# A change to a kernel

A Trainium2 kernel in raw Bass. Each change is traced through the code before it is run; then its result is given, and at the end why.

## The inputs

From the reference program:

~~~python
kernel_name = 'mk_decoder_postln_d1_seqx_r8_8b29e0'
~~~

The reference program's inputs, by name, type and shape:

~~~text
x: float32 [4, 256, 256]
itok_BxS_13_99985: int32 [4, 256]
ctx_2048: float32 [4, 256, 256]
L0_attn_Wq: float32 [256, 256]
L0_attn_bq: float32 [256]
L0_attn_Wk: float32 [256, 64]
L0_attn_bk: float32 [64]
L0_attn_Wv: float32 [256, 64]
L0_attn_bv: float32 [64]
L0_attn_Wo: float32 [256, 256]
L0_attn_bo: float32 [256]
L0_ffn_W_up: float32 [256, 256]
L0_ffn_W_down: float32 [256, 256]
L0_ffn_W_gate: float32 [8, 256]
L0_ffn_W_expert: float32 [256, 256]
~~~

## The kernel

This version passes the check below. Parts that the changes do not touch are left out, as marked.

~~~python
from contextlib import ExitStack
import numpy as np
import concourse.bass as bass
from concourse import mybir
F32 = mybir.dt.float32
F32R = mybir.dt.float32r
BF16 = mybir.dt.bfloat16
I32 = mybir.dt.int32
ALU = mybir.AluOpType
ACT = mybir.ActivationFunctionType
AX = mybir.AxisListType
P = 128
B, S, D = 4, 256, 256
NT = S // P
ND = D // P
H, G = 16, 4
R = H // G
HD = D // H
KVW = G * HD
E = 4
VOCAB = 12500
TPE = VOCAB // E
NG = 8
EPS = 1e-5
MASK = -4.0e9
SCALE = float(HD) ** -0.5
QPARTS = (0, 0, 0, 1, 1, 2)
KPARTS = (0, 1, 2, 0, 1, 0)
NPART = len(QPARTS)
KQ = NPART * HD
HB = P // HD
NQB = H // HB
UNITS = 3
VW = 2 * HD
def steps():
    yield "xsplit", 0, 0
    for b in (0, 1):
        yield from (("project", b, 0), ("project", b, 1), ("split", b, 0), ("project", b, 2),
                    ("split", b, 1), ("low", b, 0), ("xsplit", b + 1, 0), ("split", b, 2), ("low", b, 1),
                    ("project", b, 3), ("low", b, 2))
    yield from (("max", 0, u) for u in range(UNITS * G))
    yield "maxrow", 0, 0
    for b in range(B + 2):
        o, p, m, n = b - 2, b - 1, b + 1, b + 2
        between = (
            (("heads", p, 0), ("project", n, 0), ("heads", p, 1)),
            (("x2t", o, 0), ("project", n, 1), ("split", n, 0), ("x2t", o, 1)),
            (("attnt", p, 0), ("attnt", p, 1), ("low", n, 0), ("split", n, 1), ("up", o, 0)),
            (("wo", p, 0), ("wo", p, 1), ("low", n, 1)),
            (("gate", o, 0), ("norm1", p, 0), ("norm1", p, 1), ("gate", o, 1)),
            (("x1t", p, 0), ("mix", o, 0), ("x1t", p, 1), ("mix", o, 1), ("project", n, 2)),
            (("expert", p, 0), ("ffn", o, 0)),
            (("expert", p, 1), ("ffn", o, 1), ("split", n, 2)),
            (("down", p, 0), ("norm3", o, 0), ("expert", p, 2)),
# ... lines 55 to 65 left out
SHARED = 3
SHARED_USES = {"project": 1, "maxrow": 1, "pv": 1, "heads": 1, "attnt": 1, "wo": 1, "x1t": 1, "expert": 1, "x2t": 1,
               "up": 1, "gate": 1, "ffn": 1}
def shared_use():
    n, first = 0, {}
    for s in steps():
        first[s] = n
        n += SHARED_USES.get(s[0], 0)
    return first
def decoder_layer(nc, a):
    first_use = shared_use()
    with ExitStack() as ctx:
        def sb(name, shape, dt=F32):
            return ctx.enter_context(nc.sbuf_tensor(name, shape, dt))
        def bank(name, shape):
            return ctx.enter_context(nc.psum_tensor(name, shape, F32))
        def sem(name):
            return ctx.enter_context(nc.semaphore(name))
# ... lines 84 to 100 left out
        w_gx_hi, w_gx_lo = sb("w_gx_hi", [P, ND, D + NG], F32R), sb("w_gx_lo", [P, ND, D + NG], F32R)
        w_dn = sb("w_dn", [P, ND, D])
        half_power = sb("half_power", [P, NT])
        tok = sb("tok", [P, B * S], I32)
        route = sb("route", [P, E, B * S], BF16)
        x_bo = sb("x_bo", [P, B * NT, D])
        xt = sb("xt", [P, ND, 2, S])
        xt_hi, xt_lo = sb("xt_hi", [P, ND, 2, S], F32R), sb("xt_lo", [P, ND, 2, S], F32R)
        rc, rs = sb("rc", [P, 2, S]), sb("rs", [P, 2, S])
        qk_rot, qk_rest = sb("qk_rot", [P, 3, S]), sb("qk_rest", [P, 3, S])
        qk_parts = sb("qk_parts", [P, 3, 3, S], BF16)
        q_st = sb("q_st", [KQ + 1, 2, H, S], BF16)
        k_st = sb("k_st", [KQ + 1, 3, G, S], BF16)
        v_st = sb("v_st", [P, 2, NT, G, VW])
# ... lines 115 to 125 left out
        x1, x2 = sb("x1", [P, NT, D]), sb("x2", [P, NT, D])
        x1t_hi, x1t_lo = sb("x1t_hi", [P, ND, S], F32R), sb("x1t_lo", [P, ND, S], F32R)
        x2t_hi, x2t_lo = sb("x2t_hi", [P, ND, S], F32R), sb("x2t_lo", [P, ND, S], F32R)
        th, sq = sb("th", [P, 2, ND, S]), sb("sq", [P, 2, ND, S])
        hid = sb("hid", [P, 2, ND, S])
        up_t = sb("up_t", [P, ND, S])
        top = sb("top", [P, NT, 8])
        gd, ge, gs, gr, gw, gt = (sb(n, [P, NT]) for n in ("gd", "ge", "gs", "gr", "gw", "gt"))
        moe, moe_x = sb("moe", [P, NT, D]), sb("moe_x", [P, NT, D])
# ... lines 135 to 141 left out
        names = ("w_qk_hi w_qk_lo xt_hi xt_lo w_ex_hi w_ex_lo w_ffn_hi w_ffn_lo consts pool_consts route_ge route_mid "
                 "route_done x_bo_done proj_mm v_mm rope_cos rope_sin rot_done hi_part rest_done mid_part parts_done "
                 "max_mm max_red mxt_mm score_mm exp_done masked_done pv_mm heads_mm "
                 "rden_done attn_mm wo_mm x1_done x1t_mm x1t_hi_done "
                 "gate_mm tanh_done sqr_done hid_done down_mm  x2_done x2t_mm x2t_hi_done up_mm "
                 "gx_mm top_done gdiff_done gexp_done gsum_done grec_done gw_done moe_x_done ffn_mm "
                 "y_done").split()
        s = {n: sem(n) for n in names}
        z_done, stats_done, mv_done, veps_done, rstd_done = (
            [sem(f"{n}{k}") for k in range(3)] for n in ("z_done", "stats_done", "mv_done", "veps_done", "rstd_done"))
        moved = [sem(f"moved{i}") for i in range(3)]
        mx_moved = [sem(f"mx_moved{i}") for i in range(2)]
        stored = [sem(f"stored{i}") for i in range(2)]
        shared_read = [sem(f"shared_read{i}") for i in range(SHARED)]
        MOVED = 16 * NPART
        def take_shared(pe, step, k=0):
            n = first_use[step] + k
            if n >= SHARED:
                pe.wait_ge(shared_read[n % SHARED], n // SHARED)
            return shared[n % SHARED]
        def shared_of(step, k=0):
            n = first_use[step] + k
            return shared[n % SHARED], shared_read[n % SHARED], n // SHARED + 1
        def wait_shared(eng, step, k=0):
            _, read, value = shared_of(step, k)
            eng.wait_ge(read, value)
        def three_pass(pe, out, w_hi, w_lo, m_hi, m_lo):
            n = len(w_hi)
            for k in range(n):
                pe.matmul(out, w_hi[k], m_hi[k], start=(k == 0), stop=False)
                pe.matmul(out, w_hi[k], m_lo[k], start=False, stop=False)
                last = pe.matmul(out, w_lo[k], m_hi[k], start=False, stop=(k == n - 1))
            return last
        block = ctx.enter_context(nc.Block())
        @block.sync
        def _(sp):
            def load(dst, src, signal):
                sp.dma_start(dst, src).then_inc(signal, 16)
            w_qk_view = a["w_qk"].rearrange("(k p) n -> p k n", p=P)
            load(w_qk[:, :, 0:P], w_qk_view[:, :, 0:P], ld["w_k"])
            xt_view = a["x_t"].rearrange("(k p) (b s) -> p k b s", p=P, b=B)
            load(xt[:, :, 0, :], xt_view[:, :, 0, :], ld_xt[0])
            load(w_qk[:, :, P:5 * P], w_qk_view[:, :, P:5 * P], ld["w_q"])
            load(cos[:, :], a["cos"], ld["tabs"])
            load(sin[:, :], a["sin"], ld["tabs"])
            load(rope_k[:, :], a["rope_k"], ld["tabs"])
            load(b_qk[:, :], a["b_qk"], ld["tabs"])
            load(w_v[:, :, :], a["w_v"].rearrange("(k p) n -> p k n", p=P), ld["w_v"])
            load(bv_all[:, :, :], a["b_v"].rearrange("(o t n) -> o t n", o=1, t=1).to_broadcast([P, NT, KVW]),
                 ld["w_v"])
            load(xt[:, :, 1, :], xt_view[:, :, 1, :], ld_xt[1])
            load(causal[:, :, :], a["causal"].rearrange("p (r k) -> p r k", r=R), ld["mask"])
            load(ident_bf[:, :], a["ident_bf"], ld["mask"])
            load(ident[:, :], a["ident"], ld["mask"])
            load(tok[:, :], a["tok"].rearrange("b s -> (b s)").rearrange("(o n) -> o n", o=1)
                 .to_broadcast([P, B * S]), ld["tok"])
            load(w_ex[:, :, :, :], a["w_ex"].rearrange("(k p) (e f) -> p k e f", p=P, e=E), ld["w_ex"])
            load(x_bo[:, :, :], a["x"].rearrange("(t p) d -> p t d", p=P), ld["x"])
            load(bo_all[:, :], a["b_o"].rearrange("(o n) -> o n", o=1).to_broadcast([P, D]), ld["x"])
            load(w_o[:, :, :], a["w_o"].rearrange("(k p) n -> p k n", p=P), ld["w_o"])
            load(w_up[:, :, :], a["w_up"].rearrange("(k p) n -> p k n", p=P), ld["w_ffn"])
            load(w_gx[:, :, :], a["w_gx"].rearrange("(k p) n -> p k n", p=P), ld["w_ffn"])
            load(w_dn[:, :, :], a["w_dn"].rearrange("(k p) n -> p k n", p=P), ld["w_ffn"])
            for step in steps():
                name, b, i = step
                c = b % 2
                if name == "project" and i == 3 and b + 2 < B:
                    sp.wait_ge(s["v_mm"], b + 1)
                    sp.wait_ge(s["xt_lo"], b + 1)
                    load(xt[:, :, c, :], xt_view[:, :, b + 2, :], ld_xt[b + 2])
                elif name == "low":
                    sp.wait_ge(s["parts_done"], 3 * b + i + 1)
                    read = (UNITS * G * (b - 2), UNITS * G * (b - 2) + UNITS * G // 2, UNITS * G * (b - 1))[i]
                    if b >= (3, 2, 2)[i]:
                        sp.wait_ge(s["score_mm"], read)
                    for n in range(NPART):
                        rows = slice(n * HD, (n + 1) * HD)
                        if i:
                            dst = q_st[rows, c, HB * (i - 1):HB * i, :]
                            src = qk_parts[:, i, QPARTS[n], :]
                        else:
                            dst = k_st[rows, b % 3, :, :]
                            src = qk_parts[0:KVW, i, KPARTS[n], :]
                        sp.dma_start(dst, src).then_inc(moved[i], 16)
                elif name == "maxrow":
                    wait_shared(sp, step)
                    sp.dma_start(q_st[KQ:KQ + 1, c, :, :], neg_mx[:, c, :]).then_inc(mx_moved[c], 16)
                elif name == "norm3":
                    sp.wait_ge(s["y_done"], NT * b + i + 1)
                    t = NT * b + i
                    sp.dma_start(a["out"][t * P:(t + 1) * P, :], y_out[:, c, i, :]).then_inc(stored[c], 16)
            sp.wait_ge(stored[0], 16 * NT * 2)
            sp.wait_ge(stored[1], 16 * NT * 2)
        @block.tensor
        def _(pe):
            for step in steps():
# ... lines 238 to 262 left out
                elif name == "max":
                    g, u = divmod(i, UNITS)
                    if i == 0:
                        pe.wait_ge(moved[0], MOVED * (b + 1))
                        pe.wait_ge(moved[1], MOVED * (b + 1))
                        pe.wait_ge(ld["mask"], 48)
                    if i == UNITS * G // 2:
                        pe.wait_ge(moved[2], MOVED * (b + 1))
                    n = UNITS * G * b + i
                    if n >= 2:
                        pe.wait_ge(s["max_red"], n - 1)
# ... lines 274 to 307 left out
                elif name == "pv":
                    ps = take_shared(pe, step)
                    wait_shared(pe, ("project", b, 3))
                    pe.wait_ge(s["exp_done"], UNITS * G * (b + 1))
                    pe.wait_ge(s["masked_done"], 2 * G * (b + 1))
# ... lines 313 to 348 left out
                elif name == "expert":
                    ps = take_shared(pe, step)
                    pe.wait_ge(s["w_ex_lo"], 1)
                    for t in range(NT):
                        wait_shared(pe, ("x1t", b, t))
                    for m in range(ND):
                        cols = slice(m * P, (m + 1) * P)
                        last = three_pass(pe, ps[:, m * S:(m + 1) * S],
# ... lines 357 to 359 left out
                                          [x1t_lo[:, k, :] for k in range(ND)])
                    last.then_inc(s["gate_mm"], 1)
                elif name == "down":
                    n = E * b + i
                    pe.wait_ge(s["hid_done"], n + 1)
                    if i == 0 and b:
                        pe.wait_ge(z_done[1], b)
                    for t in range(NT):
                        for k in range(ND):
                            last = pe.matmul(down_ps[:, t, :], hid[:, n % 2, k, t * P:(t + 1) * P],
                                             w_ex[:, k, i, :], start=(i == 0 and k == 0 and t == 0),
                                             stop=(i == E - 1 and k == ND - 1), skip_group_check=True)
                    last.then_inc(s["down_mm"], 1)
                elif name == "up":
                    ps = take_shared(pe, step)
                    pe.wait_ge(s["w_ffn_lo"], 2)
                    for t in range(NT):
                        wait_shared(pe, ("x2t", b, t))
                    for m in range(ND):
                        cols = slice(m * P, (m + 1) * P)
                        last = three_pass(pe, ps[:, m * S:(m + 1) * S],
# ... lines 381 to 383 left out
                                          [x2t_lo[:, k, :] for k in range(ND)])
                    last.then_inc(s["up_mm"], 1)
                elif name == "gate":
                    ps = take_shared(pe, step)
                    tt = slice(i * P, (i + 1) * P)
                    three_pass(pe, ps[:, 0:D + NG],
                               [x2t_hi[:, k, tt] for k in range(ND)], [x2t_lo[:, k, tt] for k in range(ND)],
                               [w_gx_hi[:, k, :] for k in range(ND)], [w_gx_lo[:, k, :] for k in range(ND)],
                               ).then_inc(s["gx_mm"], 1)
                elif name == "ffn":
                    ps = take_shared(pe, step)
                    wait_shared(pe, ("up", b, 0))
                    for k in range(ND):
                        last = pe.matmul(ps[:, 0:D], up_t[:, k, i * P:(i + 1) * P], w_dn[:, k, :],
# ... lines 398 to 400 left out
        def _(act):
            for n, cols in enumerate((slice(0, P), slice(P, 5 * P))):
                act.wait_ge(ld[("w_k", "w_q")[n]], 16)
                act.activation(w_qk_hi[:, :, cols], w_qk[:, :, cols], ACT.Copy).then_inc(s["w_qk_hi"], 1)
            def ffn_highs():
                act.wait_ge(ld["w_ffn"], 48)
                for w, hi in ((w_up, w_up_hi), (w_gx, w_gx_hi)):
                    act.activation(hi[:, :, :], w[:, :, :], ACT.Copy).then_inc(s["w_ffn_hi"], 1)
            def expert_highs():
                act.wait_ge(ld["w_ex"], 16)
                act.activation(w_ex_hi[:, :, :, :], w_ex[:, :, :, :], ACT.Copy).then_inc(s["w_ex_hi"], 1)
            for step in steps():
                name, b, i = step
# ... lines 414 to 420 left out
                       .then_inc(s["exp_done"], 1)
                elif name == "project" and i < 3:
                    act.wait_ge(s["rot_done"], 3 * b + i + 1)
                    if b:
                        act.wait_ge(moved[i], MOVED * b)
                    rows = slice(0, P if i else KVW)
                    act.activation(qk_parts[rows, i, 0, :], qk_rot[rows, i, :], ACT.Copy)\
                       .then_inc(s["hi_part"], 1)
                elif name == "split":
                    rows = slice(0, P if i else KVW)
                    act.wait_ge(s["rest_done"], 3 * b + i + 1)
                    act.activation(qk_parts[rows, i, 1, :], qk_rest[rows, i, :], ACT.Copy)\
                       .then_inc(s["mid_part"], 1)
                elif name == "maxrow":
                    ps, read, _ = shared_of(step)
                    act.wait_ge(s["mxt_mm"], b + 1)
                    if b >= 2:
                        act.wait_ge(mx_moved[c], 16 * (b // 2))
                    act.activation(neg_mx[:, c, :], ps[0:H, 0:S], ACT.Copy, scale=-1.0).then_inc(read, 1)
                    if b == 0:
                        expert_highs()
                        ffn_highs()
                elif name == "pv":
                    n = NT * b + i
                    ps, read, _ = shared_of(step)
                    act.wait_ge(s["pv_mm"], n + 1)
                    if b:
                        act.wait_ge(s["heads_mm"], n - NT + 1)
                    act.activation(heads_t[:, i, :], ps[:, :], ACT.Copy).then_inc(read, 1)
                elif name == "attnt":
                    n = NT * b + i
# ... lines 452 to 455 left out
                    act.activation(attn_t[:, i, :, :], ps[:, 0:D].rearrange("p (k q) -> p k q", k=ND),
                                   ACT.Copy).then_inc(read, 1)
                elif name in ("x1t", "x2t"):
                    ps, _, _ = shared_of(step)
                    act.wait_ge(s[name + "_mm"], NT * b + i + 1)
                    if b and name == "x1t":
                        act.wait_ge(s["gate_mm"], E * b)
                    if b and name == "x2t":
                        act.wait_ge(s["gx_mm"], NT * b)
                    hi = x1t_hi if name == "x1t" else x2t_hi
                    act.activation(hi[:, :, i * P:(i + 1) * P], ps[:, 0:D].rearrange("p (k q) -> p k q", k=ND),
                                   ACT.Copy).then_inc(s[name + "_hi_done"], 1)
                elif name == "expert":
                    n = E * b + i
                    ps, read, _ = shared_of(step)
                    act.wait_ge(s["gate_mm"], n + 1)
                    if n >= 2:
                        act.wait_ge(s["hid_done"], n - 1)
                    g = ps[:, :].rearrange("p (m q) -> p m q", m=ND)
                    act.activation(th[:, n % 2, :, :], g, ACT.Tanh, scale=0.5).then_inc(s["tanh_done"], 1)
                    act.activation(sq[:, n % 2, :, :], g, ACT.Square).then_inc(read, 1)
                elif name == "up":
                    ps, read, _ = shared_of(step)
                    act.wait_ge(s["up_mm"], b + 1)
                    if b:
                        act.wait_ge(s["ffn_mm"], NT * b)
                    act.activation(up_t[:, :, :], ps[:, :].rearrange("p (m q) -> p m q", m=ND),
                                   ACT.Relu).then_inc(read, 1)
                elif name == "gate":
                    n = NT * b + i
                    act.wait_ge(s["gdiff_done"], n + 1)
                    if b:
                        act.wait_ge(s["gw_done"], n - NT + 1)
                    act.activation(ge[:, i:i + 1], gd[:, i:i + 1], ACT.Exp).then_inc(s["gexp_done"], 1)
                elif name == "mix":
                    n = NT * b + i
                    ps, read, _ = shared_of(("gate", b, i))
                    act.wait_ge(s["gw_done"], n + 1)
                    if b:
                        act.wait_ge(s["moe_x_done"], n - NT + 1)
                    act.activation(moe[:, i, :], ps[:, 0:D], ACT.Copy, scale=gw[:, i:i + 1]).then_inc(read, 1)
        @block.vector
        def _(dve):
            dve.memset(v_st[:, :, :, :, :], 1.0).then_inc(s["consts"], 1)
            def moments(k, b, t):
                n = NT * b + t + 1
                dve.bn_stats(stats[:, k, t, :], z[:, k, t, :]).then_inc(stats_done[k], 1)
                dve.wait_ge(stats_done[k], n)
                if b:
                    dve.wait_ge(rstd_done[k], n - NT)
                dve.bn_aggr(mv[:, k, t, :], stats[:, k, t, :]).then_inc(mv_done[k], 1)
            def normalise(k, b, t, out, signal):
                dve.wait_ge(rstd_done[k], NT * b + t + 1)
                dve.tensor_scalar(out, z[:, k, t, :], mv[:, k, t, 0:1], rstd[:, k, t:t + 1],
                                  ALU.subtract, ALU.mult).then_inc(signal, 1)
            for step in steps():
                name, b, i = step
# ... lines 513 to 527 left out
                elif name == "project":
# ... lines 529 to 536 left out
                    if i in (1, 2):
                        dve.scalar_tensor_tensor(out=rc[:, n % 2, :], in0=ps[:, 0:S],
                                                 scalar=b_qk[:, 2 * i - 1:2 * i], in1=cos[:, :],
                                                 op0=ALU.add, op1=ALU.mult).then_inc(s["rope_cos"], 1)
                        dve.scalar_tensor_tensor(out=rs[:, n % 2, :], in0=ps[:, S:2 * S],
                                                 scalar=b_qk[:, 2 * i:2 * i + 1], in1=sin[:, :],
                                                 op0=ALU.add, op1=ALU.mult).then_inc(read, 1)
                    elif i == 0:
                        dve.scalar_tensor_tensor(out=rc[0:KVW, n % 2, :], in0=ps[0:KVW, 0:S],
                                                 scalar=b_qk[0:KVW, 0:1], in1=rope_k[0:KVW, :],
                                                 op0=ALU.add, op1=ALU.mult).then_inc(s["rope_cos"], 1)
                        dve.scalar_tensor_tensor(out=rs[0:KVW, n % 2, :], in0=ps[KVW:P, 0:S],
                                                 scalar=b_qk[KVW:P, 0:1], in1=rope_k[KVW:P, :],
                                                 op0=ALU.add, op1=ALU.mult).then_inc(read, 1)
                    if i < 3:
                        dve.wait_ge(s["rope_cos"], n + 1)
                        dve.wait_ge(shared_of(step)[1], shared_of(step)[2])
                        if b:
                            dve.wait_ge(s["rest_done"], 3 * b + i - 2)
                            dve.wait_ge(s["hi_part"], 3 * b + i - 2)
                        dve.tensor_tensor(qk_rot[rows, i, :], rc[rows, n % 2, :], rs[rows, n % 2, :],
                                          ALU.add).then_inc(s["rot_done"], 1)
                    else:
                        dve.wait_ge(s["v_mm"], b + 1)
# ... lines 561 to 565 left out
                        dve.tensor_tensor(v_st[:, c, :, :, 0:HD],
                                          ps[:, 0:NT * KVW].rearrange("p (t g d) -> p t g d", t=NT, g=G),
                                          bv_all[:, :, :].rearrange("p t (g d) -> p t g d", g=G),
                                          ALU.add).then_inc(read, 1)
                elif name == "split":
                    rows = slice(0, P if i else KVW)
                    dve.wait_ge(s["hi_part"], 3 * b + i + 1)
                    if b:
                        dve.wait_ge(s["parts_done"], 3 * b + i - 2)
                        dve.wait_ge(s["mid_part"], 3 * b + i - 2)
                    dve.tensor_tensor(qk_rest[rows, i, :], qk_rot[rows, i, :], qk_parts[rows, i, 0, :],
                                      ALU.subtract).then_inc(s["rest_done"], 1)
                elif name == "low":
                    rows = slice(0, P if i else KVW)
                    dve.wait_ge(s["mid_part"], 3 * b + i + 1)
                    dve.tensor_tensor(qk_parts[rows, i, 2, :], qk_rest[rows, i, :], qk_parts[rows, i, 1, :],
                                      ALU.subtract).then_inc(s["parts_done"], 1)
                elif name == "max":
                    if b >= 2 and i == 0:
# ... lines 585 to 589 left out
                    dve.tensor_reduce(mx[:, c, int(u > 0), h:h + nh],
                                      max_ps[n % 2][:, :].rearrange("p (h k) -> p h k", h=nh),
                                      AX.X, ALU.max).then_inc(s["max_red"], 1)
                elif name == "maxrow" and b == 0:
                    dve.wait_ge(s["w_ex_hi"], 1)
                    dve.tensor_tensor(w_ex_lo[:, :, :, :], w_ex[:, :, :, :], w_ex_hi[:, :, :, :].bitcast(F32),
                                      ALU.subtract).then_inc(s["w_ex_lo"], 1)
                    dve.wait_ge(ld["tok"], 16)
                    dve.tensor_scalar(route[:, 0, :], tok[:, :], float(TPE), 0.5, ALU.is_lt, ALU.mult)\
                       .then_inc(s["route_ge"], 1)
                    for e in range(1, E):
                        dve.tensor_scalar(route[:, e, :], tok[:, :], float(e * TPE), 0.5, ALU.is_ge,
                                          ALU.mult).then_inc(s["route_ge"], 1)
                    dve.wait_ge(s["route_ge"], E)
                    for e in range(1, E - 1):
                        dve.tensor_tensor(route[:, e, :], route[:, e, :], route[:, e + 1, :],
                                          ALU.subtract).then_inc(s["route_done"], 1)
                        dve.wait_ge(s["route_done"], e)
                elif name == "maxrow" and b == 1:
                    dve.wait_ge(s["w_ffn_hi"], 2)
                    for w, hi, lo in ((w_up, w_up_hi, w_up_lo), (w_gx, w_gx_hi, w_gx_lo)):
                        dve.tensor_tensor(lo[:, :, :], w[:, :, :], hi[:, :, :].bitcast(F32),
                                          ALU.subtract).then_inc(s["w_ffn_lo"], 1)
                elif name == "heads":
                    n = NT * b + i
# ... lines 615 to 621 left out
                    dve.tensor_tensor(attn[:, i, :].rearrange("p (g r d) -> p r g d", r=R, g=G),
                                      view[:, :, :, 0:HD],
                                      rden[:, i, :, :].unsqueeze(3).to_broadcast([P, R, G, HD]),
                                      ALU.mult).then_inc(read, 1)
                elif name == "wo":
                    n = NT * b + i
# ... lines 628 to 630 left out
                    if b:
                        dve.wait_ge(s["x1_done"], n - NT + 1)
                    dve.tensor_tensor(z[:, 0, i, :], ps[:, 0:D], x_bo[:, n, :], ALU.add).then_inc(read, 1)
                    dve.wait_ge(read, value)
                    moments(0, b, i)
# ... lines 636 to 646 left out
                                      hi[:, :, i * P:(i + 1) * P].bitcast(F32), ALU.subtract).then_inc(read, 1)
                elif name == "expert":
                    n = E * b + i
                    dve.wait_ge(s["tanh_done"], n + 1)
                    dve.wait_ge(s["sqr_done"], n + 1)
                    if n >= 2:
                        dve.wait_ge(s["down_mm"], n - 1)
                    dve.scalar_tensor_tensor(out=hid[:, n % 2, :, :].rearrange("p k q -> p (k q)"),
                                             in0=th[:, n % 2, :, :].rearrange("p k q -> p (k q)"), scalar=1.0,
                                             in1=sq[:, n % 2, :, :].rearrange("p k q -> p (k q)"),
                                             op0=ALU.add, op1=ALU.mult).then_inc(s["hid_done"], 1)
                elif name == "down" and i == E - 1:
                    dve.wait_ge(s["down_mm"], E * (b + 1))
                    dve.wait_ge(s["x1_done"], NT * (b + 1))
                    if b:
                        dve.wait_ge(s["x2_done"], NT * b)
                    dve.tensor_tensor(z[:, 1, :, :], down_ps[:, :, :], x1[:, :, :], ALU.add).then_inc(z_done[1], 1)
                    dve.wait_ge(z_done[1], b + 1)
                    for t in range(NT):
                        moments(1, b, t)
                elif name == "norm2":
                    n = NT * b + i
                    if b:
                        dve.wait_ge(s["x2t_mm"], n - NT + 1)
                        dve.wait_ge(s["moe_x_done"], n - NT + 1)
                    normalise(1, b, i, x2[:, i, :], s["x2_done"])
                elif name == "gate":
# ... lines 674 to 681 left out
                elif name == "mix":
                    n = NT * b + i
                    j = slice(i, i + 1)
                    dve.wait_ge(s["gexp_done"], n + 1)
                    dve.tensor_scalar(gs[:, j], ge[:, j], 1.0, None, ALU.add).then_inc(s["gsum_done"], 1)
                    dve.wait_ge(s["gsum_done"], n + 1)
                    dve.reciprocal(gr[:, j], gs[:, j]).then_inc(s["grec_done"], 1)
                    dve.wait_ge(s["grec_done"], n + 1)
                    if b:
                        wait_shared(dve, ("gate", b - 1, i))
                    dve.scalar_tensor_tensor(out=gw[:, j], in0=ge[:, j], scalar=gr[:, j], in1=gr[:, j],
                                             op0=ALU.mult, op1=ALU.add).then_inc(s["gw_done"], 1)
                elif name == "ffn":
                    n = NT * b + i
                    ps, read, value = shared_of(step)
                    dve.wait_ge(s["ffn_mm"], n + 1)
                    dve.wait_ge(s["moe_x_done"], n + 1)
                    if b:
                        dve.wait_ge(s["y_done"], n - NT + 1)
                    dve.tensor_tensor(z[:, 2, i, :], ps[:, 0:D], moe_x[:, i, :], ALU.add).then_inc(read, 1)
                    dve.wait_ge(read, value)
                    moments(2, b, i)
# ... lines 704 to 708 left out
        def _(pool):
            pool.memset(k_st[KQ:KQ + 1, :, :, :], 1.0).then_inc(s["pool_consts"], 1)
            pool.wait_ge(s["pool_consts"], 1)
            pool.memset(half_power[:, :], -0.5).then_inc(s["pool_consts"], 1)
            pool.wait_ge(s["pool_consts"], 2)
            def power(k, b, t):
                n = NT * b + t + 1
                pool.wait_ge(mv_done[k], n)
                pool.tensor_scalar(veps[:, k, t:t + 1], mv[:, k, t, 1:2], EPS, None, ALU.add)\
                    .then_inc(veps_done[k], 1)
                pool.wait_ge(veps_done[k], n)
                if b:
                    pool.wait_ge(s[("x1_done", "x2_done", "y_done")[k]], n - NT)
                pool.tensor_tensor(rstd[:, k, t:t + 1], veps[:, k, t:t + 1], half_power[:, t:t + 1], ALU.pow)\
                    .then_inc(rstd_done[k], 1)
            for step in steps():
                name, b, i = step
                if name == "maxrow":
                    pool.wait_ge(ld["x"], 32)
                    for t in range(NT):
                        last = pool.tensor_tensor(x_bo[:, NT * b + t, :], x_bo[:, NT * b + t, :], bo_all[:, :],
                                                  ALU.add)
                    last.then_inc(s["x_bo_done"], 1)
                elif name == "probs":
                    if i % UNITS != 1:
                        pool.wait_ge(s["exp_done"], UNITS * G * b + i + 1)
                        block_p = probs[:, i, :].rearrange("p (h q) -> p h q", h=R)
                        pool.affine_select(out=block_p, in_=block_p, compare_op=ALU.is_ge, fill=0.0, base=0,
                                           pattern=[[0, R], [1, P]], channel_multiplier=-1)\
                            .then_inc(s["masked_done"], 1)
                elif name == "wo":
                    power(0, b, i)
                elif name == "expert":
                    n = E * b + i
                    if n == 0:
                        pool.wait_ge(s["route_ge"], E)
                        pool.wait_ge(s["route_done"], E - 2)
                    wait_shared(pool, step)
                    for k in range(ND):
                        last = pool.tensor_tensor(sq[:, n % 2, k, :], sq[:, n % 2, k, :],
                                                  route[:, i, b * S:(b + 1) * S], ALU.mult)
                    last.then_inc(s["sqr_done"], 1)
                elif name == "down" and i == E - 1:
                    for t in range(NT):
                        power(1, b, t)
                elif name == "mix":
                    n = NT * b + i
                    wait_shared(pool, ("gate", b, i))
                    pool.wait_ge(s["x2_done"], n + 1)
                    if b:
                        wait_shared(pool, ("ffn", b - 1, i))
                    pool.tensor_tensor(moe_x[:, i, :], moe[:, i, :], x2[:, i, :], ALU.add)\
                        .then_inc(s["moe_x_done"], 1)
                elif name == "ffn":
                    power(2, b, i)
def rope_tables():
    inv = (1.0 / np.float32(1000000.0) ** (np.arange(0, HD, 2, dtype=np.float32) / np.float32(HD))).astype(np.float32)
    ang = np.arange(S, dtype=np.float32)[None, :] * inv[:, None]
    cos = np.concatenate([np.cos(ang), np.cos(ang)]).astype(np.float32)
    sin = np.concatenate([-np.sin(ang), np.sin(ang)]).astype(np.float32)
    k = np.concatenate([np.repeat(cos, G, 0), np.repeat(sin, G, 0)])
    return np.repeat(cos, HB, 0), np.repeat(sin, HB, 0), k
def by_dim(w, heads):
    w = w.reshape(w.shape[0], heads, HD)
    both = w, np.concatenate([w[:, :, HD // 2:], w[:, :, :HD // 2]], -1)
    return [v.transpose(0, 2, 1).reshape(w.shape[0], -1) for v in both]
def qk_columns(wq, wk):
    blocks = by_dim(wk, G)
    for i in range(NQB):
        blocks += by_dim(wq[:, i * P:(i + 1) * P], HB)
    return np.concatenate(blocks, 1)
def kernel(x, itok_BxS_13_99985, ctx_2048, L0_attn_Wq, L0_attn_bq, L0_attn_Wk, L0_attn_bk, L0_attn_Wv,
# ... lines 781 to 784 left out
    x, tok, ctx = (np.asarray(v) for v in (x, itok_BxS_13_99985, ctx_2048))
    wq, bq, wk, bk, wv, bv, wo, bo = (np.asarray(v) for v in (
        L0_attn_Wq, L0_attn_bq, L0_attn_Wk, L0_attn_bk, L0_attn_Wv, L0_attn_bv, L0_attn_Wo, L0_attn_bo))
# ... lines 788 to 791 left out
    arrays = {
# ... lines 793 to 805 left out
        "causal": np.tile(mask, (1, R)).astype(ml_dtypes.bfloat16),
# ... lines 807 to 809 left out
    a = {k[3:]: nc.dram_tensor(k, v.shape, mybir.dt.from_np(v.dtype), kind="ExternalInput").ap()
         for k, v in arrays.items()}
    a["out"] = nc.dram_tensor("out", (B * S, D), F32, kind="ExternalOutput").ap()
# ... lines 813 to 816 left out
~~~

## The check

Each version is built for the chip and then run in the instruction-level simulator with its race detector on. The run must end, and the outputs must be finite and agree with the reference within bounds. A version can fail by a data race, a semaphore race, a deadlock, NaN or inf, wrong values, a read of memory that it has not written, or a refusal by the build. The simulator fills memory that was never written with NaN and refuses most reads of bytes that still belong to an earlier tile.

## Change 1, to the kernel above

~~~diff
--- before.py
+++ after.py
@@ -37,7 +37,7 @@
     for b in (0, 1):
         yield from (("project", b, 0), ("project", b, 1), ("split", b, 0), ("project", b, 2),
                     ("split", b, 1), ("low", b, 0), ("xsplit", b + 1, 0), ("split", b, 2), ("low", b, 1),
-                    ("project", b, 3), ("low", b, 2))
+                    ("project", b, 3), ("low", b, 2), ("weights", b, 0))
     yield from (("max", 0, u) for u in range(UNITS * G))
     yield "maxrow", 0, 0
     for b in range(B + 2):
@@ -45,10 +45,10 @@
         between = (
             (("heads", p, 0), ("project", n, 0), ("heads", p, 1)),
             (("x2t", o, 0), ("project", n, 1), ("split", n, 0), ("x2t", o, 1)),
-            (("attnt", p, 0), ("attnt", p, 1), ("low", n, 0), ("split", n, 1), ("up", o, 0)),
-            (("wo", p, 0), ("wo", p, 1), ("low", n, 1)),
-            (("gate", o, 0), ("norm1", p, 0), ("norm1", p, 1), ("gate", o, 1)),
-            (("x1t", p, 0), ("mix", o, 0), ("x1t", p, 1), ("mix", o, 1), ("project", n, 2)),
+            (("attnt", p, 0), ("attnt", p, 1), ("low", n, 0), ("split", n, 1), ("gate", o, 0)),
+            (("wo", p, 0), ("wo", p, 1), ("low", n, 1), ("gate", o, 1)),
+            (("up", o, 0), ("norm1", p, 0), ("norm1", p, 1)),
+            (("x1t", p, 0), ("x1t", p, 1), ("mix", o, 0), ("mix", o, 1), ("project", n, 2)),
             (("expert", p, 0), ("ffn", o, 0)),
             (("expert", p, 1), ("ffn", o, 1), ("split", n, 2)),
             (("down", p, 0), ("norm3", o, 0), ("expert", p, 2)),
@@ -101,14 +101,13 @@
         w_gx_hi, w_gx_lo = sb("w_gx_hi", [P, ND, D + NG], F32R), sb("w_gx_lo", [P, ND, D + NG], F32R)
         w_dn = sb("w_dn", [P, ND, D])
         half_power = sb("half_power", [P, NT])
-        tok = sb("tok", [P, B * S], I32)
         route = sb("route", [P, E, B * S], BF16)
         x_bo = sb("x_bo", [P, B * NT, D])
         xt = sb("xt", [P, ND, 2, S])
         xt_hi, xt_lo = sb("xt_hi", [P, ND, 2, S], F32R), sb("xt_lo", [P, ND, 2, S], F32R)
         rc, rs = sb("rc", [P, 2, S]), sb("rs", [P, 2, S])
         qk_rot, qk_rest = sb("qk_rot", [P, 3, S]), sb("qk_rest", [P, 3, S])
-        qk_parts = sb("qk_parts", [P, 3, 3, S], BF16)
+        qk_parts = sb("qk_parts", [P, 2, 3, 3, S], BF16)
         q_st = sb("q_st", [KQ + 1, 2, H, S], BF16)
         k_st = sb("k_st", [KQ + 1, 3, G, S], BF16)
         v_st = sb("v_st", [P, 2, NT, G, VW])
@@ -128,6 +127,7 @@
         x2t_hi, x2t_lo = sb("x2t_hi", [P, ND, S], F32R), sb("x2t_lo", [P, ND, S], F32R)
         th, sq = sb("th", [P, 2, ND, S]), sb("sq", [P, 2, ND, S])
         hid = sb("hid", [P, 2, ND, S])
+        tok = hid[:, :, :, :].rearrange("p a k q -> p (a k q)").bitcast(I32)
         up_t = sb("up_t", [P, ND, S])
         top = sb("top", [P, NT, 8])
         gd, ge, gs, gr, gw, gt = (sb(n, [P, NT]) for n in ("gd", "ge", "gs", "gr", "gw", "gt"))
@@ -143,13 +143,13 @@
                  "route_done x_bo_done proj_mm v_mm rope_cos rope_sin rot_done hi_part rest_done mid_part parts_done "
                  "max_mm max_red mxt_mm score_mm exp_done masked_done pv_mm heads_mm "
                  "rden_done attn_mm wo_mm x1_done x1t_mm x1t_hi_done "
-                 "gate_mm tanh_done sqr_done hid_done down_mm  x2_done x2t_mm x2t_hi_done up_mm "
+                 "gate_mm sq_done sqr_done hid_done down_mm  x2_done x2t_mm x2t_hi_done up_mm "
                  "gx_mm top_done gdiff_done gexp_done gsum_done grec_done gw_done moe_x_done ffn_mm "
                  "y_done").split()
         s = {n: sem(n) for n in names}
         z_done, stats_done, mv_done, veps_done, rstd_done = (
             [sem(f"{n}{k}") for k in range(3)] for n in ("z_done", "stats_done", "mv_done", "veps_done", "rstd_done"))
-        moved = [sem(f"moved{i}") for i in range(3)]
+        moved = [[sem(f"moved{i}_{c}") for c in range(2)] for i in range(3)]
         mx_moved = [sem(f"mx_moved{i}") for i in range(2)]
         stored = [sem(f"stored{i}") for i in range(2)]
         shared_read = [sem(f"shared_read{i}") for i in range(SHARED)]
@@ -193,7 +193,7 @@
             load(causal[:, :, :], a["causal"].rearrange("p (r k) -> p r k", r=R), ld["mask"])
             load(ident_bf[:, :], a["ident_bf"], ld["mask"])
             load(ident[:, :], a["ident"], ld["mask"])
-            load(tok[:, :], a["tok"].rearrange("b s -> (b s)").rearrange("(o n) -> o n", o=1)
+            load(tok, a["tok"].rearrange("b s -> (b s)").rearrange("(o n) -> o n", o=1)
                  .to_broadcast([P, B * S]), ld["tok"])
             load(w_ex[:, :, :, :], a["w_ex"].rearrange("(k p) (e f) -> p k e f", p=P, e=E), ld["w_ex"])
             load(x_bo[:, :, :], a["x"].rearrange("(t p) d -> p t d", p=P), ld["x"])
@@ -218,11 +218,11 @@
                         rows = slice(n * HD, (n + 1) * HD)
                         if i:
                             dst = q_st[rows, c, HB * (i - 1):HB * i, :]
-                            src = qk_parts[:, i, QPARTS[n], :]
+                            src = qk_parts[:, c, i, QPARTS[n], :]
                         else:
                             dst = k_st[rows, b % 3, :, :]
-                            src = qk_parts[0:KVW, i, KPARTS[n], :]
-                        sp.dma_start(dst, src).then_inc(moved[i], 16)
+                            src = qk_parts[0:KVW, c, i, KPARTS[n], :]
+                        sp.dma_start(dst, src).then_inc(moved[i][c], 16)
                 elif name == "maxrow":
                     wait_shared(sp, step)
                     sp.dma_start(q_st[KQ:KQ + 1, c, :, :], neg_mx[:, c, :]).then_inc(mx_moved[c], 16)
@@ -263,11 +263,11 @@
                 elif name == "max":
                     g, u = divmod(i, UNITS)
                     if i == 0:
-                        pe.wait_ge(moved[0], MOVED * (b + 1))
-                        pe.wait_ge(moved[1], MOVED * (b + 1))
+                        pe.wait_ge(moved[0][c], MOVED * (b // 2 + 1))
+                        pe.wait_ge(moved[1][c], MOVED * (b // 2 + 1))
                         pe.wait_ge(ld["mask"], 48)
                     if i == UNITS * G // 2:
-                        pe.wait_ge(moved[2], MOVED * (b + 1))
+                        pe.wait_ge(moved[2][c], MOVED * (b // 2 + 1))
                     n = UNITS * G * b + i
                     if n >= 2:
                         pe.wait_ge(s["max_red"], n - 1)
@@ -421,15 +421,15 @@
                        .then_inc(s["exp_done"], 1)
                 elif name == "project" and i < 3:
                     act.wait_ge(s["rot_done"], 3 * b + i + 1)
-                    if b:
-                        act.wait_ge(moved[i], MOVED * b)
+                    if b >= 2:
+                        act.wait_ge(moved[i][c], MOVED * (b // 2))
                     rows = slice(0, P if i else KVW)
-                    act.activation(qk_parts[rows, i, 0, :], qk_rot[rows, i, :], ACT.Copy)\
+                    act.activation(qk_parts[rows, c, i, 0, :], qk_rot[rows, i, :], ACT.Copy)\
                        .then_inc(s["hi_part"], 1)
                 elif name == "split":
                     rows = slice(0, P if i else KVW)
                     act.wait_ge(s["rest_done"], 3 * b + i + 1)
-                    act.activation(qk_parts[rows, i, 1, :], qk_rest[rows, i, :], ACT.Copy)\
+                    act.activation(qk_parts[rows, c, i, 1, :], qk_rest[rows, i, :], ACT.Copy)\
                        .then_inc(s["mid_part"], 1)
                 elif name == "maxrow":
                     ps, read, _ = shared_of(step)
@@ -437,9 +437,8 @@
                     if b >= 2:
                         act.wait_ge(mx_moved[c], 16 * (b // 2))
                     act.activation(neg_mx[:, c, :], ps[0:H, 0:S], ACT.Copy, scale=-1.0).then_inc(read, 1)
-                    if b == 0:
-                        expert_highs()
-                        ffn_highs()
+                elif name == "weights":
+                    (expert_highs, ffn_highs)[b]()
                 elif name == "pv":
                     n = NT * b + i
                     ps, read, _ = shared_of(step)
@@ -472,8 +471,8 @@
                     if n >= 2:
                         act.wait_ge(s["hid_done"], n - 1)
                     g = ps[:, :].rearrange("p (m q) -> p m q", m=ND)
-                    act.activation(th[:, n % 2, :, :], g, ACT.Tanh, scale=0.5).then_inc(s["tanh_done"], 1)
-                    act.activation(sq[:, n % 2, :, :], g, ACT.Square).then_inc(read, 1)
+                    act.activation(sq[:, n % 2, :, :], g, ACT.Square).then_inc(s["sq_done"], 1)
+                    act.activation(th[:, n % 2, :, :], g, ACT.Tanh, scale=0.5).then_inc(read, 1)
                 elif name == "up":
                     ps, read, _ = shared_of(step)
                     act.wait_ge(s["up_mm"], b + 1)
@@ -486,14 +485,10 @@
                     act.wait_ge(s["gdiff_done"], n + 1)
                     if b:
                         act.wait_ge(s["gw_done"], n - NT + 1)
+                        act.wait_ge(s["moe_x_done"], n - NT + 1)
                     act.activation(ge[:, i:i + 1], gd[:, i:i + 1], ACT.Exp).then_inc(s["gexp_done"], 1)
-                elif name == "mix":
-                    n = NT * b + i
-                    ps, read, _ = shared_of(("gate", b, i))
-                    act.wait_ge(s["gw_done"], n + 1)
-                    if b:
-                        act.wait_ge(s["moe_x_done"], n - NT + 1)
-                    act.activation(moe[:, i, :], ps[:, 0:D], ACT.Copy, scale=gw[:, i:i + 1]).then_inc(read, 1)
+                    ps, read, _ = shared_of(step)
+                    act.activation(moe[:, i, :], ps[:, 0:D], ACT.Copy).then_inc(read, 1)
         @block.vector
         def _(dve):
             dve.memset(v_st[:, :, :, :, :], 1.0).then_inc(s["consts"], 1)
@@ -573,12 +568,12 @@
                     if b:
                         dve.wait_ge(s["parts_done"], 3 * b + i - 2)
                         dve.wait_ge(s["mid_part"], 3 * b + i - 2)
-                    dve.tensor_tensor(qk_rest[rows, i, :], qk_rot[rows, i, :], qk_parts[rows, i, 0, :],
+                    dve.tensor_tensor(qk_rest[rows, i, :], qk_rot[rows, i, :], qk_parts[rows, c, i, 0, :],
                                       ALU.subtract).then_inc(s["rest_done"], 1)
                 elif name == "low":
                     rows = slice(0, P if i else KVW)
                     dve.wait_ge(s["mid_part"], 3 * b + i + 1)
-                    dve.tensor_tensor(qk_parts[rows, i, 2, :], qk_rest[rows, i, :], qk_parts[rows, i, 1, :],
+                    dve.tensor_tensor(qk_parts[rows, c, i, 2, :], qk_rest[rows, i, :], qk_parts[rows, c, i, 1, :],
                                       ALU.subtract).then_inc(s["parts_done"], 1)
                 elif name == "max":
                     if b >= 2 and i == 0:
@@ -590,22 +585,22 @@
                     dve.tensor_reduce(mx[:, c, int(u > 0), h:h + nh],
                                       max_ps[n % 2][:, :].rearrange("p (h k) -> p h k", h=nh),
                                       AX.X, ALU.max).then_inc(s["max_red"], 1)
-                elif name == "maxrow" and b == 0:
+                elif name == "weights" and b == 0:
                     dve.wait_ge(s["w_ex_hi"], 1)
                     dve.tensor_tensor(w_ex_lo[:, :, :, :], w_ex[:, :, :, :], w_ex_hi[:, :, :, :].bitcast(F32),
                                       ALU.subtract).then_inc(s["w_ex_lo"], 1)
                     dve.wait_ge(ld["tok"], 16)
-                    dve.tensor_scalar(route[:, 0, :], tok[:, :], float(TPE), 0.5, ALU.is_lt, ALU.mult)\
+                    dve.tensor_scalar(route[:, 0, :], tok, float(TPE), 0.5, ALU.is_lt, ALU.mult)\
                        .then_inc(s["route_ge"], 1)
                     for e in range(1, E):
-                        dve.tensor_scalar(route[:, e, :], tok[:, :], float(e * TPE), 0.5, ALU.is_ge,
+                        dve.tensor_scalar(route[:, e, :], tok, float(e * TPE), 0.5, ALU.is_ge,
                                           ALU.mult).then_inc(s["route_ge"], 1)
                     dve.wait_ge(s["route_ge"], E)
                     for e in range(1, E - 1):
                         dve.tensor_tensor(route[:, e, :], route[:, e, :], route[:, e + 1, :],
                                           ALU.subtract).then_inc(s["route_done"], 1)
                         dve.wait_ge(s["route_done"], e)
-                elif name == "maxrow" and b == 1:
+                elif name == "weights" and b == 1:
                     dve.wait_ge(s["w_ffn_hi"], 2)
                     for w, hi, lo in ((w_up, w_up_hi, w_up_lo), (w_gx, w_gx_hi, w_gx_lo)):
                         dve.tensor_tensor(lo[:, :, :], w[:, :, :], hi[:, :, :].bitcast(F32),
@@ -647,7 +642,7 @@
                                       hi[:, :, i * P:(i + 1) * P].bitcast(F32), ALU.subtract).then_inc(read, 1)
                 elif name == "expert":
                     n = E * b + i
-                    dve.wait_ge(s["tanh_done"], n + 1)
+                    wait_shared(dve, step)
                     dve.wait_ge(s["sqr_done"], n + 1)
                     if n >= 2:
                         dve.wait_ge(s["down_mm"], n - 1)
@@ -687,10 +682,13 @@
                     dve.wait_ge(s["gsum_done"], n + 1)
                     dve.reciprocal(gr[:, j], gs[:, j]).then_inc(s["grec_done"], 1)
                     dve.wait_ge(s["grec_done"], n + 1)
-                    if b:
-                        wait_shared(dve, ("gate", b - 1, i))
                     dve.scalar_tensor_tensor(out=gw[:, j], in0=ge[:, j], scalar=gr[:, j], in1=gr[:, j],
                                              op0=ALU.mult, op1=ALU.add).then_inc(s["gw_done"], 1)
+                    dve.wait_ge(s["gw_done"], n + 1)
+                    wait_shared(dve, ("gate", b, i))
+                    dve.scalar_tensor_tensor(out=moe_x[:, i, :], in0=moe[:, i, :], scalar=gw[:, j],
+                                             in1=x2[:, i, :], op0=ALU.mult, op1=ALU.add)\
+                       .then_inc(s["moe_x_done"], 1)
                 elif name == "ffn":
                     n = NT * b + i
                     ps, read, value = shared_of(step)
@@ -743,7 +741,7 @@
                     if n == 0:
                         pool.wait_ge(s["route_ge"], E)
                         pool.wait_ge(s["route_done"], E - 2)
-                    wait_shared(pool, step)
+                    pool.wait_ge(s["sq_done"], n + 1)
                     for k in range(ND):
                         last = pool.tensor_tensor(sq[:, n % 2, k, :], sq[:, n % 2, k, :],
                                                   route[:, i, b * S:(b + 1) * S], ALU.mult)
@@ -751,14 +749,6 @@
                 elif name == "down" and i == E - 1:
                     for t in range(NT):
                         power(1, b, t)
-                elif name == "mix":
-                    n = NT * b + i
-                    wait_shared(pool, ("gate", b, i))
-                    pool.wait_ge(s["x2_done"], n + 1)
-                    if b:
-                        wait_shared(pool, ("ffn", b - 1, i))
-                    pool.tensor_tensor(moe_x[:, i, :], moe[:, i, :], x2[:, i, :], ALU.add)\
-                        .then_inc(s["moe_x_done"], 1)
                 elif name == "ffn":
                     power(2, b, i)
 def rope_tables():
~~~

### Trace

1. Hunks in order.
- `steps()`: adds `("weights", b, 0)` to the prologue. Moves `("gate", o, 0)` to group 3 and `("gate", o, 1)` to group 4, puts `("up", o, 0)` in group 5, and swaps an x1t and a mix.
- `tok`: no longer its own buffer; it becomes an int32 view of `hid`.
- `qk_parts`: gains a parity axis `c`; `moved[i]` becomes `moved[i][c]`, with new wait values in max, project and low.
- `tanh_done` is replaced by `sq_done`; Square now comes first and Tanh carries the shared `read`.
- ACT "weights" takes over `expert_highs` and `ffn_highs`; DVE "weights" takes over the `_lo` and route work.
- ACT gate: copies PSUM to `moe` unscaled and increments `read`; ACT mix is removed.
- DVE mix: computes `moe_x` from `moe`, `gw` and `x2`; Pool mix is removed.
- Pool expert: waits on `sq_done`.

2. Space. `qk_parts` grows from 3*3*256*2 = 4608 B to 9216 B per partition and `tok` gives back 1024*4 = 4096 B. The net growth is 512 B, which is small.

3. `tok` over `hid`. `hid` is 2*2*256 fp32 = 1024 words, the size of `tok`. The DMA writes it, DVE waits `ld["tok"], 16`, and four tensor_scalar ops read it, followed by `dve.wait_ge(s["route_ge"], E)`. The first write of `hid` is the DVE expert step, later on the same engine and after that wait. The view is safe.

4. Parity semaphores. For b=0 and 2 (c=0) the values are 96 and 192. Max waits `MOVED * (b // 2 + 1)`: 96, 96, 192, 192 for b=0..3. Project b=2 has ACT wait `moved[i][0]` >= 96, which is all six DMAs of b=0. Do DMAs of b=2 reach that semaphore early? They are issued after `parts_done` of b=2, which follows `hi_part` of b=2 and so ACT's wait. DVE's write of part 2 follows through `mid_part`. The increments cannot mix.

5. Weights. ACT "weights" 0 waits `ld["w_ex"]` only, and DVE waits `w_ex_hi`. The loads sit at the head of the SP queue, so nothing can cycle. PE expert still waits `w_ex_lo`.

6. Expert on ACT, Pool and DVE. ACT writes `sq` and increments `sq_done`; Pool waits n+1 and rewrites `sq`; DVE waits `sqr_done` and the shared read, which now marks Tanh. For n>=2 ACT waits `hid_done` n-1 before overwriting both. PE reuse of the bank waits for Tanh's read, and ACT's queue is strict FIFO with Square in front. Square's completion also reaches DVE through Pool. This closes.

7. Gate and mix on ACT and DVE. ACT waits `gdiff_done` n+1, so DVE's earlier PSUM work on that bank is behind it; it then copies to `moe`, guarded by `moe_x_done` n-1 for b>=1. DVE waits `gw_done` and `wait_shared(dve, ("gate", b, i))`, so `moe` is complete. `x2` reaches the gate only through the x2t transposes. `moe_x` is overwritten after ffn of b-1, which read it on DVE itself; that ffn's read was waited for by `dve.wait_ge(read, value)`. The operands are SBUF fp32 tensors with a [P,1] scalar, which is legal on VectorE.

8. PE gate after the reorder. The printed step is `ps = take_shared(pe, step)`, `tt = ...`, then three_pass over `x2t_hi[:, k, tt]`, `x2t_lo[:, k, tt]` and `w_gx_*`. It waits neither for x2t nor for `w_ffn_lo`. Those waits stand in "up": `pe.wait_ge(s["w_ffn_lo"], 2)` and `wait_shared(pe, ("x2t", b, t))` for both t. Previously up preceded both gates in PE order; now both gates precede up. Does anything else order the gates behind x2t's writers?

9. The only remaining wait is `take_shared`: use m waits for the reader of use m-3. Count uses from x2t(o,0)=k, one slot each. Part of `steps` is left out, but absent batches must be dropped, since no batch 4 or above exists, and pv belongs after the scores.
- b=3: o=1, p=2, n=5 is absent. x2t(1,0)=k, x2t(1,1)=k+1, attnt(2,0)=k+2, attnt(2,1)=k+3 (waits for k), gate(1,0)=k+4 (waits for k+1). Covered by accident.
- b=2 (o=0, p=1, n=4 absent) and b=4 (o=2, p=3) count the same and are covered. There `w_gx_lo` is also ordered, because DVE made it before its x2t subtraction.

10. Last trip, b=5: o=3, p=4 and n=7 are absent, so heads, project and attnt all vanish. The uses are x2t(3,0)=k, x2t(3,1)=k+1, gate(3,0)=k+2, gate(3,1)=k+3, up=k+4. Gate(3,0) waits for the reader of k-1, an earlier step of another kind. Gate(3,1) waits for the reader of k, that is x2t(3,0), while its operand is tile 1, whose reader is k+1.

11. Could another path order gate(3,0)? PE must have passed the x2t(3,1) transposes, whose input is `x2` tile 1. That normalise is a norm2 step, absent from printed groups 1 to 9, and it must come before x2t; so it precedes the x2t(3,0) subtraction on DVE and says nothing of that later write. x2t(3,1) itself takes slot k+1 and waits for k-2. The transposes write PSUM and do not wait for ACT's copy of tile 0 or for DVE's low part. The PE lines of x2t are left out, and a wait there on its own tile's low part would have to follow its own transposes; likely there is none.

12. The consequence: ACT writes `x2t_hi[:, :, 0:P]` and then DVE writes `x2t_lo[:, :, 0:P]`, ending in `read`, while PE issues gate(3,0) straight after its transposes and reads both. The engines run independently and only semaphores order them. The same bytes were written for batch 2, so they hold finite old data and not NaN. The pair is a plain read against an unordered write. Gate(3,1) has the same gap on columns P:2P.

13. Remaining places. Up after the gates still carries its waits; ffn waits for up. No slot cycle appears: gate's read comes from ACT after `gdiff_done`, before ACT's up, and DVE's gate needs only PE's `gx_mm`.

14. Weighing. Everything else closes. The fault is at the drain trip, where attnt no longer pads the slot rotation and gate(3,0) and gate(3,1) read `x2t_hi` and `x2t_lo` with no wait. Stale values could also make the output wrong, but the race detector should report the unordered pair first. The forecast is a data race; the remaining doubt is the unseen part of `steps`.

Verdict before the run: it fails with a data race (chance of passing: 6 in 100).

### Result

The version failed with a data race.

~~~text
RaceCondition: Single-core race (core 0)
READ(x2t_hi) without proper synchronization with prior op WRITE(x2t_hi) which is Activation instruction #159, but this READ is only synchronized with Activation instructions through #158.
Prior Instruction I-1842 : ACT Activation wait:S[gx_mm]>=6 out=[dt.float32r@x2t_hi_set:[[512, 128], [256, 2], [1, 128]]] in=[dt.float32@shared1_set:[[512, 128], [1, 256]], 0, 1, 0] func=ActivationFunctionType.Copy  update:S[x2t_hi_done]++1
Current Instruction I-1451 :  PE Matmult wait:S[shared_read0]>=33 out=[dt.float32@shared0_set:[[512, 128], [1, 264]]] in=[dt.float32r@w_gx_hi_set:[[528, 128], [1, 264]], dt.float32r@x2t_hi_set:[[512, 128], [1, 128]]] start_tensor_calc=True stop_tensor_calc=False tile_size=(128, 128) tile_position=(0, 0) 
~~~

## Trying a fix

Steps 8, 10 and 12 found it. `gx_mm>=6` on the ACT write is batch 3's x2t into `x2t_hi` from shared1; `shared_read0>=33` on the PE read is only gate(3,0)'s slot wait. Each gate needs its own tile's x2t wait, plus `w_ffn_lo`, both left behind in `up`.

~~~diff
--- before.py
+++ after.py
@@ -386,4 +386,6 @@
                 elif name == "gate":
                     ps = take_shared(pe, step)
+                    pe.wait_ge(s["w_ffn_lo"], 2)
+                    wait_shared(pe, ("x2t", b, i))
                     tt = slice(i * P, (i + 1) * P)
                     three_pass(pe, ps[:, 0:D + NG],
~~~

The x2t read increment comes from DVE's `x2t_lo` subtraction, which follows ACT's `x2t_hi` copy, so each gate now starts after both writes of its tile. In ordinary trips the slot may already be reused, but that later increment follows the counted ones, so the wait stays sound. DVE reaches x2t without needing a gate of that batch, so no cycle appears. The remaining risk is a fault in the drain that the race hid. Chance of passing: 90 in 100.

The patched version passed the check.

The run confirms that ordering each gate behind its own tile's x2t read removes the race, drain included; it was not run on a chip. The patch cures the fault, and the new order of steps stays. "plus `w_ffn_lo`" overstates: DVE's `weights` 1 precedes its x2t subtraction, so the tile wait implies that guard, which no run tested alone. That the subtraction follows ACT's copy rests on left-out lines, and so does the claim that DVE reaches x2t without a gate of that batch; the passing run agrees with both.

## Why change 1 failed

The rule is that a reader of an operand that another engine wrote needs a wait, its own or an earlier one on its engine, that orders it after that write, as the Trainium skill's architecture page has it: engines run independently and are ordered only by semaphores. Before the change, "up" carried that wait and preceded both gates on PE, so in-order PE covered them in every trip.

On a chip the matmul could take batch 2's values: harm, not run.

The trace in hindsight. Steps 8 to 10 decided it: the waits left behind in "up", then the slot count in which gate(3,0) "waits for the reader of k-1". Step 11 leaned on unprinted norm2 placement and x2t lines on PE, and step 9 on the unprinted end of `steps`; the result bears both out as far as the race needs. The `x2t_lo` pair and gate(3,1)'s gap in step 12 are not in the message; the patched version's per-tile wait closes both. Step 1 is wrong in one word: max and project get new wait values, but "low" waits on no `moved` semaphore and only increments `moved[i][c]`. Step 13's "needs only PE's `gx_mm`" rests on left-out lines of DVE's gate.

To carry over. When a step is moved ahead of another on the same engine, list the waits that the other performed for it, and check the drain trips, where missing steps change which slot a rotating-buffer wait covers.
